# A change to a kernel

A Trainium2 kernel in raw Bass. Each change is traced through the code before it is run; then its result is given, and at the end why.

## The inputs

From the reference program:

~~~python
kernel_name = 'mk_adaln_ffn_d1_seqx_r4_237bf5'
_drawn_inputs = setup_inputs
def setup_inputs(seed: int=0):
    np.random.seed(seed)
    _w = jnp.asarray
    def _rec_inputs():
        import jax
        import jax.numpy as jnp
        _rk = jax.random.key(seed)
        x = -7.109e-05 + 0.9999 * jax.random.normal(jax.random.fold_in(_rk, 1), (128, 64, 1024), jnp.float32)
        _lenS = 64 - jax.random.randint(jax.random.fold_in(_rk, 7), (128,), 0, max(1, 64 // 4) + 1, jnp.int32)
        _lenS2 = 64 - jax.random.randint(jax.random.fold_in(_rk, 8), (128,), 0, max(1, 64 // 4) + 1, jnp.int32)
        itok_B_0_15 = jax.random.randint(jax.random.fold_in(_rk, 11), (128,), 0, 16, jnp.int32)
        return (x, itok_B_0_15)
    x, itok_B_0_15 = _rec_inputs()
    def _L0_cond_setup():
        import jax, jax.numpy as jnp
        import numpy as np
        B, C, T = (64, 64, 1024)
        S, D = (16, 64)
        key = jax.random.key(seed)
        k1, k2, k3 = jax.random.split(key, 3)
        x = jax.random.normal(k1, (B, C, T), dtype=jnp.float32)
        condition = jax.random.randint(k2, (B,), 0, S, dtype=jnp.int64)
        bound = float(np.sqrt(6.0 / C))
        weights = jax.random.uniform(k3, (S, C, D), dtype=jnp.float32, minval=-bound, maxval=bound)
        return {'x': x, 'condition': condition, 'weights': weights}
    _L0_cond_all = _L0_cond_setup()
    _L0_cond_in = {k: v for k, v in _L0_cond_all.items() if k in ('weights',)}
    del _L0_cond_all
    def _L0_ffn_setup():
        import jax, jax.numpy as jnp
        import numpy as np
        B, S, IN, OUT = (4, 512, 1024, 1024)
        key = jax.random.key(seed)
        k_x, k_w, k_s, k_b = jax.random.split(key, 4)
        x = jax.random.normal(k_x, (B, S, IN), dtype=jnp.float16)
        w_q = jax.random.randint(k_w, (IN, OUT), -128, 128, dtype=jnp.int32).astype(jnp.int8)
        scale = (jax.random.uniform(k_s, (OUT,), dtype=jnp.float32) * 0.02 + 0.001).astype(jnp.float16)
        bias = jax.random.normal(k_b, (OUT,), dtype=jnp.float16)
        return {'x': x, 'w_q': w_q, 'scale': scale, 'bias': bias}
    _L0_ffn_all = _L0_ffn_setup()
    _L0_ffn_in = {k: v for k, v in _L0_ffn_all.items() if k in ('w_q', 'scale', 'bias')}
    del _L0_ffn_all
    return {'x': x, 'itok_B_0_15': itok_B_0_15, 'L0_cond_weights': _L0_cond_in['weights'], 'L0_ffn_w_q': _L0_ffn_in['w_q'], 'L0_ffn_scale': _L0_ffn_in['scale'], 'L0_ffn_bias': _L0_ffn_in['bias']}
def setup_inputs(seed=0):
    import zlib
    import numpy as np
    out = dict(_drawn_inputs(seed))
    spreads = {}
    factors = {}
    for name, (base, spread) in spreads.items():
        noise = np.random.default_rng([zlib.crc32(name.encode()), seed]).standard_normal(out[name].shape)
        drawn = base * np.exp(spread * noise) if base else spread * noise
        out[name] = jnp.asarray(drawn.astype(out[name].dtype))
    for name, factor in factors.items():
        out[name] = (out[name] * factor).astype(out[name].dtype)
    return out
~~~

## The kernel

This version passes the check below.

~~~python
import concourse.bass as bass
from concourse import mybir
from contextlib import ExitStack
def cond_ffn_residual(
    nc: bass.Bass,
    x: bass.AP,
    cond: bass.AP,
    cond_w: bass.AP,
    w_q_words: bass.AP,
    scale: bass.AP,
    bias: bass.AP,
    out: bass.AP,
):
    fp32 = mybir.dt.float32
    fp32r = mybir.dt.float32r
    fp16 = mybir.dt.float16
    int8 = mybir.dt.int8
    int32 = mybir.dt.int32
    bf16 = mybir.dt.bfloat16
    ALU = mybir.AluOpType
    ACT = mybir.ActivationFunctionType
    P = 128
    Q = 32
    NQ = P // Q
    B, C, T = x.shape
    _, S, D = cond_w.shape
    O = bias.shape[0]
    BP = P // C
    PAIRS = B // BP
    KT = T // P
    TQ = T // NQ
    NH = 512
    HALVES = O // NH
    SLOTS = 4
    ROUNDS = PAIRS // SLOTS
    TWO = 2
    GP = HALVES * BP
    DMA = 16
    WARM = (5, 16)
    S3_LATE = 4
    WQ_BLOCKS = [(0, 2), (2, 4), (4, KT)]
    WQ_BLOCK_OF = [n for n, (lo, hi) in enumerate(WQ_BLOCKS) for _ in range(lo, hi)]
    GROUPS = [0, 2, 1, 3]
    LAST = PAIRS - 1
    END_PIECES = [slice(0, NH), slice(NH, NH + NH // 2), slice(NH + NH // 2, O)]
    END_S3 = 4
    PLAIN = PAIRS - SLOTS
    F16 = 2 * 4
    ONE = 2.0 ** -25
    SUM_RANGE = (2.0 ** -100, 2.0 ** 102)
    EXPONENT = 0x7F000000
    KH = KT // 2
    x_pairs = x.rearrange("(n b) c t -> n (b c) t", b=BP)
    out_pairs = out.rearrange("(n b) d o -> n (b d) o", b=BP)
    wq_tiles = w_q_words.rearrange("(g k t) o -> g t k o", g=NQ, t=Q)
    def rows(b):
        return slice(b * C, (b + 1) * C)
    def cols(h):
        return slice(h * NH, (h + 1) * NH)
    def exists(pair):
        return 0 <= pair < PAIRS if isinstance(pair, int) else True
    def scaled(pair):
        return exists(pair) and (pair >= F16 if isinstance(pair, int) else True)
    def plain(pair):
        return isinstance(pair, int) and PLAIN <= pair < PAIRS
    def later_third(pair):
        return scaled(pair + 1) and exists(pair + 2)
    def at_least(eng, semaphore, value):
        if not isinstance(value, int) or value > 0:
            eng.wait_ge(semaphore, value)
    ctx = ExitStack()
    with ctx:
        def sb(name, shape, dt):
            return ctx.enter_context(nc.sbuf_tensor(name, shape, dt))
        def pb(name, shape, dt):
            return ctx.enter_context(nc.psum_tensor(name, shape, dt))
        def sem(name):
            return ctx.enter_context(nc.semaphore(name))
        cond_sb = sb("cond_sb", [1, B], int32)
        table = sb("table", [P, S, D], fp32)
        parts = sb("parts", [P, S, 3 * D], fp32r)
        wq_words = sb("wq_words", [P, KT, O // 4], int32)
        wq_sb = wq_words[:, :, :].bitcast(int8)
        w16 = sb("w16", [P, KT, O], fp16)
        w = sb("w", [P, KT, O], fp32r)
        scale_rows = sb("scale_rows", [P, O], fp16)
        one_row = sb("one_row", [P, P], fp16)
        bias_bc = sb("bias_bc", [P, O], fp16)
        table_load = sb("table_load", [P, 1], fp32)
        idle = sb("idle", [P, NH], fp16)
        xq = [sb(f"xq{s}", [P, NQ, TQ], fp32) for s in range(SLOTS)]
        xt = [sb(f"xt{s}", [P, KT, P], fp32) for s in range(TWO)]
        xt_hi = [sb(f"xt_hi{s}", [P, KT, P], fp32r) for s in range(TWO)]
        xt_lo = [sb(f"xt_lo{s}", [P, KT, P], fp32r) for s in range(TWO)]
        gg = [[sb(f"gg{s}_{b}", [P, O], fp32r) for b in range(BP)] for s in range(TWO)]
        cw = [[sb(f"cw{s}_{b}", [P, 2 * D], fp32r) for b in range(BP)] for s in range(TWO)]
        low = sb("low", [P, O], fp32)
        lo16 = [sb(f"lo16_{s}", [P, KT, P], fp16) for s in range(TWO)]
        ones = sb("ones", [P, P], bf16)
        size = sb("size", [P, O], bf16)
        sums = [sb(f"sums{s}", [P, 1], bf16) for s in range(SLOTS)]
        clamped = sb("clamped", [P, 1], fp32)
        factor = [sb(f"factor{s}", [P, 1], fp32) for s in range(SLOTS)]
        inverse = [sb(f"inverse{s}", [P, 1], fp32) for s in range(SLOTS)]
        both = [sb(f"both{s}", [P, O], fp32) for s in range(TWO)]
        res = [sb(f"res{s}", [P, O], fp32) for s in range(SLOTS)]
        end_w = [sb(f"end_w_{n}", [P, P], fp32r) for n in ("hi", "lo")]
        end_g = [sb(f"end_g_{n}", [P, O], fp32r) for n in ("hi", "lo")]
        g_ps = [[pb(f"g_ps{s}_{h}", [P, NH], fp32) for h in range(HALVES)] for s in range(TWO)]
        o_ps = [pb(f"o_ps{b}", [P, O], fp32) for b in range(BP)]
        end_ps = g_ps[(LAST - 1) % TWO]
        s_cond = sem("cond_loaded")
        s_table = sem("table_loaded")
        s_scale = sem("scale_loaded")
        s_scale_zero = sem("scale_rows_zeroed")
        s_one = sem("one_row_ready")
        s_scale_ps = sem("scale_spread")
        s_bias = sem("bias_loaded")
        s_wq = [sem(f"wq_loaded{n}") for n in range(len(WQ_BLOCKS))]
        s_w16 = sem("w16_ready")
        s_w = sem("w_ready")
        s_idle = sem("idle_zeroed")
        s_thi = sem("table_high_ready")
        s_tlo = sem("table_low_ready")
        s_xq = [sem(f"xq_loaded{s}") for s in range(SLOTS)]
        s_x = [sem(f"x_loaded{s}") for s in range(SLOTS)]
        s_first = [{n: sem(f"pair{p}_first_half_{n}") for n in ("xt", "xt_hi", "xt_lo")} for p in range(TWO)]
        s_xt = sem("xt_ready")
        s_xthi = sem("xt_hi_ready")
        s_xtlo = sem("xt_lo_ready")
        s_g = sem("g_half_done")
        s_ghi = sem("g_hi_ready")
        s_glo = sem("g_lo_ready")
        s_cw = sem("cw_ready")
        s_o = sem("o_batch_done")
        s_low = sem("low_ready")
        s_both = sem("both_ready")
        s_xb = sem("x_plus_bias_ready")
        s_ones = sem("ones_ready")
        s_size = sem("size_summed")
        s_sum = sem("size_spread")
        s_clamped = sem("size_read")
        s_factor = sem("factor_ready")
        s_xs = sem("x_scaled")
        s_biased = sem("bias_added")
        s_xadd = [sem(f"x_added{s}") for s in range(SLOTS)]
        s_res = sem("result_ready")
        s_end_zero = sem("end_w_zeroed")
        s_end_w = sem("end_w_ready")
        s_end_hi = sem("end_g_hi_ready")
        s_end_lo = sem("end_g_lo_ready")
        s_end_o = sem("end_half_done")
        s_end_res = sem("end_piece_ready")
        s_last_out = sem("last_pair_half_stored")
        s_out = [sem(f"out_stored{s}") for s in range(SLOTS)]
        block = ctx.enter_context(nc.Block())
        def rounds(eng, period, extra):
            def one(r):
                for s in range(SLOTS):
                    period(r * SLOTS + s, s, r)
            for r in range(F16 // SLOTS):
                one(r)
            with eng.Fori(F16 // SLOTS, ROUNDS - 1) as r:
                one(r)
            one(ROUNDS - 1)
            for s in range(extra):
                period(PAIRS + s, s, ROUNDS)
        @block.sync
        def _(sp):
            def pair_of(ap, pair):
                return ap[pair, :, :] if isinstance(pair, int) else (
                    ap[bass.ds(pair, 1), :, :].rearrange("a p t -> (a p) t"))
            def load_group(pair, s, g):
                sp.dma_start(xq[s][g * Q:(g + 1) * Q, :, :],
                             pair_of(x_pairs, pair)[:, g * TQ:(g + 1) * TQ].rearrange("(q c) t -> c q t", q=NQ)
                             ).then_inc(s_xq[s], DMA)
            def load_quarters(pair, s):
                for g in GROUPS:
                    load_group(pair, s, g)
            def load_x(pair, s):
                sp.dma_start(res[s][:, :], pair_of(x_pairs, pair)).then_inc(s_x[s], DMA)
            def load_wq(n, g):
                lo, hi = WQ_BLOCKS[n]
                sp.dma_start(wq_words[g * Q:(g + 1) * Q, lo:hi, :], wq_tiles[g, :, lo:hi, :]).then_inc(s_wq[n], DMA)
            sp.dma_start(scale_rows[0:Q, :], scale.rearrange("(a o) -> a o", a=1).to_broadcast([Q, O])
                         ).then_inc(s_scale, DMA)
            for n in range(TWO):
                for g in (2, 3):
                    load_wq(n, g)
                for g in (2, 3):
                    load_group(n, n, g)
            for g in GROUPS:
                load_wq(2, g)
            for b in range(BP):
                sp.dma_start(table[rows(b), :, :], cond_w).then_inc(s_table, DMA)
            sp.dma_start(cond_sb[:, :], cond.rearrange("(a b) -> a b", a=1)).then_inc(s_cond, DMA)
            load_quarters(2, 2)
            load_quarters(3, 3)
            sp.dma_start(bias_bc[:, :], bias.rearrange("(a o) -> a o", a=1).to_broadcast([P, O])
                         ).then_inc(s_bias, DMA)
            def period(pair, s, r):
                if exists(pair + SLOTS):
                    sp.wait_ge(s_xt, pair + 1)
                    load_quarters(pair + SLOTS, s)
                if exists(pair - SLOTS) and not plain(pair - SLOTS):
                    sp.wait_ge(s_xadd[s], DMA * r)
                    sp.dma_start(pair_of(out_pairs, pair - SLOTS), res[s][:, :]).then_inc(s_out[s], DMA)
                if plain(pair - 1):
                    t = (s - 1) % SLOTS
                    sp.wait_ge(s_out[t], DMA * (ROUNDS - 1))
                    load_x(pair - 1, t)
                if plain(pair - 2) and pair - 2 < LAST - 1:
                    t = (s - 2) % SLOTS
                    sp.wait_ge(s_res, pair - 2 - PLAIN + 1)
                    sp.dma_start(out_pairs[pair - 2, :, :], res[t][:, :]).then_inc(s_out[t], DMA)
                if isinstance(pair, int) and pair - 2 >= LAST - 1:
                    if pair - 2 == LAST - 1:
                        for h in range(HALVES):
                            sp.wait_ge(s_res, LAST - 1 - PLAIN + h + 1)
                            sp.dma_start(out_pairs[LAST - 1, :, cols(h)], res[(LAST - 1) % SLOTS][:, cols(h)]
                                         ).then_inc(s_last_out, DMA)
                    else:
                        for n, c in enumerate(END_PIECES):
                            sp.wait_ge(s_end_res, n + 1)
                            sp.dma_start(out_pairs[LAST, :, c], res[LAST % SLOTS][:, c]).then_inc(s_last_out, DMA)
            rounds(sp, period, 2)
            for s in range(SLOTS):
                sp.wait_ge(s_out[s], DMA * (ROUNDS - (s >= (LAST - 1) % SLOTS)))
            sp.wait_ge(s_last_out, DMA * (HALVES + len(END_PIECES)))
        @block.gpsimd
        def _(pool):
            def take_low(pair, two):
                pool.wait_ge(s_xt, pair + 1)
                pool.wait_ge(s_xthi, pair + 1)
                nc.gpsimd.tensor_tensor(xt_lo[two][:, :, :], xt[two][:, :, :], xt_hi[two][:, :, :].bitcast(fp32),
                                        ALU.subtract).then_inc(s_xtlo, 1)
            def take_low16(pair, two):
                pool.wait_ge(s_xt, pair + 1)
                pool.wait_ge(s_xthi, pair + 1)
                nc.gpsimd.tensor_tensor(lo16[two][:, :, :], xt[two][:, :, :], xt_hi[two][:, :, :].bitcast(fp32),
                                        ALU.subtract).then_inc(s_xtlo, 1)
            def pair_of(ap, pair):
                return ap[pair, :, :] if isinstance(pair, int) else (
                    ap[bass.ds(pair, 1), :, :].rearrange("a p t -> (a p) t"))
            def bias_on_sum(pair, t):
                pool.wait_ge(s_both, BP * (pair + 1))
                nc.gpsimd.tensor_tensor(res[t][:, :], res[t][:, :], bias_bc[:, :], ALU.add).then_inc(s_biased, 1)
            def x_on_sum(pair, t):
                pool.wait_ge(s_biased, pair + 1)
                nc.gpsimd.dma_start(res[t][:, :], pair_of(x_pairs, pair), accum_op=ALU.add).then_inc(s_xadd[t], DMA)
            def scale_x(s):
                nc.gpsimd.tensor_scalar(xq[s][:, :, :], xq[s][:, :, :], factor[s][:, 0:1], 1.0, ALU.mult, ALU.mult
                                        ).then_inc(s_xs, 1)
            def add_both(pair):
                pool.wait_ge(s_xb, pair - PLAIN + 1)
                pool.wait_ge(s_both, BP * (pair + 1))
                t = pair % SLOTS
                nc.gpsimd.tensor_tensor(res[t][:, :], res[t][:, :], both[pair % TWO][:, :], ALU.add
                                        ).then_inc(s_res, 1)
            def add_bias(pair):
                t = pair % SLOTS
                pool.wait_ge(s_x[t], DMA)
                nc.gpsimd.tensor_tensor(res[t][:, :], res[t][:, :], bias_bc[:, :], ALU.add).then_inc(s_xb, 1)
            def first_low(pair, ks):
                if ks.start >= KH:
                    pool.wait_ge(s_xthi, pair + 1)
                else:
                    pool.wait_ge(s_first[pair]["xt_hi"], 1)
                if pair == 0 and ks.start < KH:
                    pool.wait_ge(s_first[0]["xt"], 1)
                else:
                    pool.wait_ge(s_xt, pair + 1)
                nc.gpsimd.tensor_tensor(xt_lo[pair][:, ks, :], xt[pair][:, ks, :], xt_hi[pair][:, ks, :].bitcast(fp32),
                                        ALU.subtract).then_inc(s_xtlo if ks.start >= KH else s_first[pair]["xt_lo"], 1)
            for n in range(2):
                nc.gpsimd.memset(end_w[n][:, :].bitcast(fp32), 0.0).then_inc(s_end_zero, 1)
            first_low(0, slice(0, 2))
            first_low(0, slice(2, KH))
            first_low(0, slice(KH, KT))
            first_low(1, slice(0, 2))
            first_low(1, slice(2, KH))
            first_low(1, slice(KH, KT))
            pool.wait_ge(s_g, HALVES)
            take_low(2, 0)
            nc.gpsimd.memset(ones[:, :], ONE).then_inc(s_ones, 1)
            pool.wait_ge(s_bias, DMA)
            pool.wait_ge(s_g, HALVES * 2)
            take_low(3, 1)
            bias_on_sum(0, 0)
            x_on_sum(0, 0)
            pool.wait_ge(s_g, HALVES * 3)
            take_low(4, 0)
            bias_on_sum(1, 1)
            x_on_sum(1, 1)
            def period(pair, s, r):
                if isinstance(pair, int) and pair < SLOTS:
                    return
                if isinstance(pair, int) and pair - 2 >= LAST - 1:
                    if pair - 2 == LAST - 1:
                        for h in range(HALVES):
                            pool.wait_ge(s_xb, LAST - 1 - PLAIN + 1)
                            pool.wait_ge(s_both, BP * (LAST - 1) + BP * (h + 1))
                            nc.gpsimd.tensor_tensor(res[(LAST - 1) % SLOTS][:, cols(h)],
                                                    res[(LAST - 1) % SLOTS][:, cols(h)],
                                                    both[(LAST - 1) % TWO][:, cols(h)], ALU.add).then_inc(s_res, 1)
                    return
                if exists(pair + 1):
                    pool.wait_ge(s_g, HALVES * pair)
                    if scaled(pair + 1):
                        take_low16(pair + 1, (s + 1) % TWO)
                    else:
                        take_low(pair + 1, (s + 1) % TWO)
                if plain(pair - 2):
                    add_both(pair - 2)
                else:
                    bias_on_sum(pair - 2, (s - 2) % SLOTS)
                    if scaled(pair + 3):
                        pool.wait_ge(s_factor, TWO * (pair + 3 - F16 + 1))
                    x_on_sum(pair - 2, (s - 2) % SLOTS)
                    if scaled(pair + 3):
                        scale_x((s + 3) % SLOTS)
                if plain(pair - 1):
                    add_bias(pair - 1)
                if plain(pair) and pair == LAST:
                    add_bias(pair)
            rounds(pool, period, 2)
        @block.scalar
        def _(act):
            def take_high(pair, two):
                act.wait_ge(s_xt, pair + 1)
                nc.scalar.activation(xt_hi[two][:, :, :], xt[two][:, :, :], ACT.Copy).then_inc(s_xthi, 1)
            def pick_scaled(pair, s):
                act.wait_ge(s_factor, TWO * (pair - F16 + 1))
                for b in range(BP):
                    c = act.value_load(cond_sb[0:1, bass.ds(pair * BP + b, 1)], min_val=0, max_val=S - 1)
                    nc.scalar.activation(cw[s % TWO][b][:, :],
                                         parts[:, bass.ds(c, 1), b * D:(b + 2) * D].bitcast(fp32)
                                         .rearrange("p a d -> p (a d)"), ACT.Copy, scale=inverse[s][:, 0:1]
                                         ).then_inc(s_cw, 1)
            def sum_size(pair, s, r):
                at_least(act, s_size, pair - F16)
                act.wait_ge(s_xq[s], DMA * NQ * (r + 1))
                with nc.allow_low_precision(reason="only the exponent of the sum is used, with room above it"):
                    nc.scalar.activation(size[:, :], xq[s][:, :, :].rearrange("p q t -> p (q t)"), ACT.Abs,
                                         accum_out=sums[s][:, 0:1]).then_inc(s_size, 1)
            def pick(pair, two):
                for b in range(BP):
                    c = act.value_load(cond_sb[0:1, bass.ds(pair * BP + b, 1)], min_val=0, max_val=S - 1)
                    nc.scalar.activation(cw[two][b][:, :],
                                         parts[:, bass.ds(c, 1), b * D:(b + 2) * D].bitcast(fp32)
                                         .rearrange("p a d -> p (a d)"), ACT.Copy).then_inc(s_cw, 1)
            def g_high(pair, two, h):
                act.wait_ge(s_g, HALVES * pair + h + 1)
                for b in range(BP):
                    nc.scalar.activation(gg[two][b][rows(b), cols(h)], g_ps[two][h][rows(b), :], ACT.Copy
                                         ).then_inc(s_ghi, 1)
            def widen(k):
                act.wait_ge(s_w16, k + 1)
                nc.scalar.activation(w[:, k, :], w16[:, k, :], ACT.Copy).then_inc(s_w, 1)
            def first_high(pair, h):
                ks = slice(h * KH, (h + 1) * KH)
                if pair == 0 and h == 0:
                    act.wait_ge(s_first[0]["xt"], 1)
                else:
                    act.wait_ge(s_xt, pair + 1)
                nc.scalar.activation(xt_hi[pair][:, ks, :], xt[pair][:, ks, :], ACT.Copy
                                     ).then_inc(s_xthi if h else s_first[pair]["xt_hi"], 1)
            def table_high(at):
                nc.scalar.activation(parts[:, :, at:at + D], table[:, :, :], ACT.Copy).then_inc(s_thi, 1)
            def take_down(pair):
                for b in range(BP):
                    act.wait_ge(s_o, BP * pair + b + 1)
                    at_least(act, s_both, BP * (pair - 1) + b + 1)
                    nc.scalar.activation(low[rows(b), :], o_ps[b][rows(1 - b), :], ACT.Copy).then_inc(s_low, 1)
            for n in range(TWO):
                lo, hi = WQ_BLOCKS[n]
                for g in (0, 1):
                    act.dma_start(wq_words[g * Q:(g + 1) * Q, lo:hi, :], wq_tiles[g, :, lo:hi, :]
                                  ).then_inc(s_wq[n], DMA)
                for g in (0, 1):
                    act.dma_start(xq[n][g * Q:(g + 1) * Q, :, :],
                                  x_pairs[n, :, g * TQ:(g + 1) * TQ].rearrange("(q c) t -> c q t", q=NQ)
                                  ).then_inc(s_xq[n], DMA)
            act.wait_ge(s_idle, 1)
            nc.scalar.activation(table_load[:, :], idle[:, 0:1], ACT.Copy)
            widen(0)
            widen(1)
            first_high(0, 0)
            first_high(0, 1)
            widen(2)
            first_high(1, 0)
            widen(3)
            first_high(1, 1)
            for k in range(KH, KT):
                widen(k)
            act.wait_ge(s_table, BP * DMA)
            table_high(0)
            table_high(2 * D)
            act.wait_ge(s_g, HALVES)
            take_high(2, 0)
            for h in range(HALVES):
                g_high(0, 0, h)
            act.wait_ge(s_thi, 2)
            act.wait_ge(s_tlo, 1)
            act.wait_ge(s_cond, DMA)
            pick(0, 0)
            for h in range(HALVES):
                g_high(1, 1, h)
            pick(1, 1)
            take_down(0)
            take_high(3, 1)
            g_high(2, 0, 0)
            pick(2, 0)
            take_down(1)
            g_high(2, 0, 1)
            def end_high(h):
                act.wait_ge(s_g, HALVES * LAST + h + 1)
                nc.scalar.activation(end_g[0][:, cols(h)], g_ps[LAST % TWO][h][:, :], ACT.Copy).then_inc(s_end_hi, 1)
            def end_pick():
                act.wait_ge(s_end_zero, 2)
                act.wait_ge(s_factor, TWO * (LAST - F16 + 1))
                for b in range(BP):
                    c = act.value_load(cond_sb[0:1, LAST * BP + b:LAST * BP + b + 1], min_val=0, max_val=S - 1)
                    for n in range(2):
                        nc.scalar.activation(end_w[n][rows(b), rows(b)],
                                             parts[rows(b), bass.ds(c, 1), n * D:(n + 1) * D].bitcast(fp32)
                                             .rearrange("p a d -> p (a d)"), ACT.Copy,
                                             scale=inverse[LAST % SLOTS][rows(b), 0:1]).then_inc(s_end_w, 1)
            def end_turn():
                end_high(0)
                for h in range(HALVES):
                    for b in range(BP):
                        act.wait_ge(s_o, BP * (LAST - 1) + b + 1)
                        act.wait_ge(s_both, BP * (LAST - 1))
                        nc.scalar.activation(low[rows(b), cols(h)], o_ps[b][rows(1 - b), cols(h)], ACT.Copy
                                             ).then_inc(s_low, 1)
            def period(pair, s, r):
                if isinstance(pair, int) and pair >= LAST:
                    if pair == LAST:
                        g_high(LAST - 1, (LAST - 1) % TWO, 1)
                        take_down(LAST - 2)
                        end_pick()
                        end_turn()
                    else:
                        end_high(1)
                    return
                if isinstance(pair, int) and pair < 3:
                    return
                if exists(pair - 1) and not (isinstance(pair, int) and pair == 3):
                    g_high(pair - 1, (s - 1) % TWO, 1)
                act.wait_ge(s_g, HALVES * pair)
                take_high(pair + 1, (s + 1) % TWO)
                act.wait_ge(s_o, BP * (pair - 1))
                if scaled(pair):
                    take_down(pair - 2)
                    g_high(pair, s % TWO, 0)
                    pick_scaled(pair, s)
                else:
                    g_high(pair, s % TWO, 0)
                    pick(pair, s % TWO)
                    if not scaled(pair + 1):
                        take_down(pair - 1)
                if scaled(pair + 4):
                    sum_size(pair + 4, s, r + 1)
            rounds(act, period, 1)
        @block.vector
        def _(dve):
            nc.vector.memset(idle[:, :], 0.0).then_inc(s_idle, 1)
            nc.vector.memset(scale_rows[Q:2 * Q, :], 0.0).then_inc(s_scale_zero, 1)
            nc.vector.memset(scale_rows[2 * Q:P, :], 0.0).then_inc(s_scale_zero, 1)
            nc.vector.memset(one_row[:, :], 0.0).then_inc(s_one, 1)
            dve.wait_ge(s_one, 1)
            nc.vector.memset(one_row[0:1, :], 1.0).then_inc(s_one, 1)
            def find_factor(pair, s, bank):
                dve.wait_ge(s_sum, pair - F16 + 1)
                nc.vector.tensor_scalar(clamped[:, 0:1], bank[:, 0:1], SUM_RANGE[0], SUM_RANGE[1], ALU.max, ALU.min
                                        ).then_inc(s_clamped, 1)
                dve.wait_ge(s_clamped, pair - F16 + 1)
                nc.vector.tensor_scalar(inverse[s][:, 0:1].bitcast(int32), clamped[:, 0:1].bitcast(int32),
                                        EXPONENT, None, ALU.bitwise_and).then_inc(s_factor, 1)
                nc.vector.tensor_scalar(factor[s][:, 0:1].bitcast(int32), clamped[:, 0:1].bitcast(int32),
                                        EXPONENT, EXPONENT, ALU.bitwise_and, ALU.bitwise_xor).then_inc(s_factor, 1)
            def transpose(pair, s, r, two):
                if scaled(pair):
                    dve.wait_ge(s_xs, pair - F16 + 1)
                else:
                    dve.wait_ge(s_xq[s], DMA * NQ * (r + 1))
                nc.vector.transpose(xt[two][:, :, :].rearrange("p j (q c) -> p q j c", c=Q),
                                    xq[s][:, :, :].rearrange("p q (j t) -> p q j t", t=Q)).then_inc(s_xt, 1)
            def g_low(pair, two, h):
                for b in range(BP):
                    dve.wait_ge(s_ghi, GP * pair + BP * h + b + 1)
                    nc.vector.tensor_tensor(gg[two][b][rows(1 - b), cols(h)], g_ps[two][h][rows(b), :],
                                            gg[two][b][rows(b), cols(h)].bitcast(fp32), ALU.subtract
                                            ).then_inc(s_glo, 1)
            def first_turn(h):
                dve.wait_ge(s_xq[0], DMA * NQ)
                nc.vector.transpose(
                    xt[0][:, h * KH:(h + 1) * KH, :].rearrange("p j (q c) -> p q j c", c=Q),
                    xq[0][:, :, h * KH * Q:(h + 1) * KH * Q].rearrange("p q (j t) -> p q j t", t=Q)
                ).then_inc(s_xt if h else s_first[0]["xt"], 1)
            def scale_w(k):
                if k == 0:
                    dve.wait_ge(s_scale_ps, HALVES)
                dve.wait_ge(s_wq[WQ_BLOCK_OF[k]], DMA * NQ)
                nc.vector.tensor_tensor(w16[:, k, :], wq_sb[:, k, :], o_ps[1][:, :], ALU.mult).then_inc(s_w16, 1)
            def add_up(pair, t, r):
                if plain(pair):
                    at_least(dve, s_res, pair - TWO - PLAIN + 1)
                    total = both[pair % TWO]
                else:
                    at_least(dve, s_out[t], DMA * r)
                    total = res[t]
                for b in range(BP):
                    dve.wait_ge(s_o, BP * pair + b + 1)
                    dve.wait_ge(s_low, BP * pair + b + 1)
                    nc.vector.tensor_tensor(total[rows(b), :], o_ps[b][rows(b), :], low[rows(b), :], ALU.add
                                            ).then_inc(s_both, 1)
            scale_w(0)
            scale_w(1)
            first_turn(0)
            first_turn(1)
            scale_w(2)
            transpose(1, 1, 0, 1)
            for k in range(3, KT):
                scale_w(k)
            dve.wait_ge(s_xtlo, 1)
            transpose(2, 2, 0, 0)
            dve.wait_ge(s_table, BP * DMA)
            dve.wait_ge(s_thi, 1)
            nc.vector.tensor_tensor(parts[:, :, D:2 * D], table[:, :, :], parts[:, :, 0:D].bitcast(fp32),
                                    ALU.subtract).then_inc(s_tlo, 1)
            dve.wait_ge(s_xtlo, 2)
            transpose(3, 3, 0, 1)
            for pair in range(TWO):
                for h in range(HALVES):
                    g_low(pair, pair, h)
            add_up(0, 0, 0)
            dve.wait_ge(s_xtlo, 3)
            transpose(4, 0, 1, 0)
            g_low(2, 0, 0)
            add_up(1, 1, 0)
            g_low(2, 0, 1)
            def end_low(h):
                dve.wait_ge(s_end_hi, h + 1)
                nc.vector.tensor_tensor(end_g[1][:, cols(h)], g_ps[LAST % TWO][h][:, :],
                                        end_g[0][:, cols(h)].bitcast(fp32), ALU.subtract).then_inc(s_end_lo, 1)
            def end_sum(h, c):
                end = res[LAST % SLOTS]
                dve.wait_ge(s_xb, SLOTS)
                dve.wait_ge(s_end_o, h + 1)
                nc.vector.tensor_tensor(end[:, c], end_ps[h][:, c.start - h * NH:c.stop - h * NH], end[:, c], ALU.add
                                        ).then_inc(s_end_res, 1)
            def end_turn():
                end_low(0)
                dve.wait_ge(s_res, LAST - 1 - TWO - PLAIN + 1)
                for h in range(HALVES):
                    for b in range(BP):
                        dve.wait_ge(s_o, BP * (LAST - 1) + b + 1)
                        dve.wait_ge(s_low, BP * (LAST - 1) + BP * h + b + 1)
                        nc.vector.tensor_tensor(both[(LAST - 1) % TWO][rows(b), cols(h)], o_ps[b][rows(b), cols(h)],
                                                low[rows(b), cols(h)], ALU.add).then_inc(s_both, 1)
            def period(pair, s, r):
                if isinstance(pair, int) and pair >= LAST:
                    if pair == LAST:
                        g_low(LAST - 1, (LAST - 1) % TWO, 1)
                        add_up(LAST - 2, (LAST - 2) % SLOTS, ROUNDS - 1)
                        end_turn()
                    else:
                        end_low(1)
                        for c in END_PIECES:
                            end_sum(c.start // NH, c)
                    return
                if isinstance(pair, int) and pair < 3:
                    return
                if exists(pair - 1) and not (isinstance(pair, int) and pair == 3):
                    g_low(pair - 1, (s - 1) % TWO, 1)
                if exists(pair + 2):
                    dve.wait_ge(s_xtlo, pair + 1)
                    transpose(pair + 2, (s + 2) % SLOTS, r + (s + 2) // SLOTS, s % TWO)
                if scaled(pair):
                    add_up(pair - 2, (s - 2) % SLOTS, r + (s - 2) // SLOTS)
                    g_low(pair, s % TWO, 0)
                else:
                    g_low(pair, s % TWO, 0)
                    if not scaled(pair + 1):
                        add_up(pair - 1, (s - 1) % SLOTS, r + (s - 1) // SLOTS)
                if scaled(pair + 3):
                    find_factor(pair + 3, (s + 3) % SLOTS, g_ps[(s + 1) % TWO][1])
            rounds(dve, period, 1)
        @block.tensor
        def _(pe):
            def product(two, h, k):
                for part in (xt_hi, xt_lo):
                    last = nc.tensor.matmul(g_ps[two][h][:, :], part[two][:, k, :], w[:, k, cols(h)],
                                            start=(k == 0 and part is xt_hi),
                                            stop=(k == KT - 1 and part is xt_lo))
                if k == KT - 1:
                    last.then_inc(s_g, 1)
            def stage2(two, h, ks=range(KT)):
                for k in ks:
                    product(two, h, k)
            def high(two, h, first):
                for k in range(KT):
                    last = nc.tensor.matmul(g_ps[two][h][:, :], xt_hi[two][:, k, :], w[:, k, cols(h)],
                                            start=(first and k == 0), stop=(not first and k == KT - 1))
                if not first:
                    last.then_inc(s_g, 1)
            def low16(two, h, first, ks=range(KT)):
                for k in ks:
                    last = nc.tensor.matmul(g_ps[two][h][:, :], lo16[two][:, k, :], w16[:, k, cols(h)],
                                            start=(first and k == 0), stop=(not first and k == KT - 1))
                if not first and KT - 1 in ks:
                    last.then_inc(s_g, 1)
            def split_done(pair):
                pe.wait_ge(s_ghi, GP * (pair + 1))
                pe.wait_ge(s_glo, GP * (pair + 1))
            def spread_size(pair, s, bank):
                pe.wait_ge(s_size, pair - F16 + 1)
                nc.tensor.matmul(bank[:, 0:1], ones[:, :], sums[s][:, 0:1], start=True, stop=True).then_inc(s_sum, 1)
            def keep_warm(count):
                for _ in range(count):
                    nc.tensor.matmul(o_ps[0][:, cols(0)], idle[:, 0:P], idle[:, :], start=True, stop=True)
            def first_part(pair, part, k):
                for h in range(HALVES):
                    nc.tensor.matmul(g_ps[pair][h][:, :], part[pair][:, k, :], w[:, k, cols(h)],
                                     start=(k == 0 and part is xt_hi), stop=False)
            def first_blocks(pair, k):
                pe.wait_ge(s_w, k + 1)
                for h in range(HALVES):
                    product(pair, h, k)
            def spread_scale():
                pe.wait_ge(s_scale, DMA)
                pe.wait_ge(s_scale_zero, 2)
                pe.wait_ge(s_one, 2)
                for h in range(HALVES):
                    nc.tensor.matmul(o_ps[1][:, cols(h)], one_row[:, :], scale_rows[:, cols(h)], start=True, stop=True
                                     ).then_inc(s_scale_ps, 1)
            def opening():
                keep_warm(WARM[0])
                spread_scale()
                keep_warm(WARM[1])
                pe.wait_ge(s_first[0]["xt_hi"], 1)
                for k in range(2):
                    pe.wait_ge(s_w, k + 1)
                    first_part(0, xt_hi, k)
                pe.wait_ge(s_first[0]["xt_lo"], 1)
                for k in range(2):
                    first_part(0, xt_lo, k)
                pe.wait_ge(s_first[0]["xt_lo"], 2)
                first_blocks(0, 2)
                pe.wait_ge(s_first[1]["xt_hi"], 1)
                for k in range(2):
                    first_part(1, xt_hi, k)
                pe.wait_ge(s_first[1]["xt_lo"], 1)
                for k in range(2):
                    first_part(1, xt_lo, k)
                pe.wait_ge(s_first[1]["xt_lo"], 2)
                first_blocks(1, 2)
                first_blocks(0, 3)
                first_blocks(1, 3)
                for pair in range(TWO):
                    pe.wait_ge(s_xthi, pair + 1)
                    pe.wait_ge(s_xtlo, pair + 1)
                    for k in range(KH, KT):
                        first_blocks(pair, k)
            def stage3_half(two, b, h):
                return nc.tensor.matmul(o_ps[b][:, cols(h)], cw[two][b][:, :], gg[two][b][:, cols(h)],
                                        start=True, stop=True)
            def stage3(pair, two):
                split_done(pair)
                pe.wait_ge(s_cw, BP * (pair + 1))
                at_least(pe, s_both, BP * pair)
                for b in range(BP):
                    for h in range(HALVES):
                        last = stage3_half(two, b, h)
                    last.then_inc(s_o, 1)
            pe.wait_ge(s_idle, 1)
            def period(pair, s, r):
                if isinstance(pair, int) and pair == 0:
                    opening()
                    return
                if isinstance(pair, int) and pair == 1:
                    return
                if isinstance(pair, int) and pair - 1 == LAST:
                    pe.wait_ge(s_end_w, 2 * BP)
                    for h in range(HALVES):
                        for part, ready in ((0, s_end_hi), (1, s_end_lo)):
                            pe.wait_ge(ready, h + 1)
                            for n in range(2):
                                last = nc.tensor.matmul(end_ps[h][:, :], end_w[n][:, :], end_g[part][:, cols(h)],
                                                        start=(part == 0 and n == 0), stop=(part == 1 and n == 1))
                        last.then_inc(s_end_o, 1)
                    return
                pe.wait_ge(s_xthi, pair + 1)
                pe.wait_ge(s_xtlo, pair + 1)
                if isinstance(pair, int) and pair == 2:
                    pe.wait_ge(s_ghi, BP)
                    pe.wait_ge(s_glo, BP)
                    stage2(0, 0, range(KH))
                    stage3(0, 0)
                    stage2(0, 0, range(KH, KT))
                    stage2(0, 1)
                    stage3(1, 1)
                    return
                if isinstance(pair, int) and pair == 3:
                    stage2(1, 0)
                    stage2(1, 1, range(S3_LATE))
                    stage3(2, 0)
                    stage2(1, 1, range(S3_LATE, KT))
                    return
                if scaled(pair):
                    two = s % TWO
                    high(two, 0, True)
                    low16(two, 0, False)
                    if exists(pair + 3):
                        split_done(pair - 1)
                        spread_size(pair + 3, (s + 3) % SLOTS, g_ps[(s + 1) % TWO][1])
                    pe.wait_ge(s_clamped, pair - F16 + 3 if exists(pair + 2) else PAIRS - F16)
                    if isinstance(pair, int) and pair == LAST:
                        low16(two, 1, True, range(END_S3))
                        stage3(LAST - 1, (LAST - 1) % TWO)
                        low16(two, 1, True, range(END_S3, KT))
                        high(two, 1, False)
                        return
                    low16(two, 1, True)
                    high(two, 1, False)
                    stage3(pair - 1, (s - 1) % TWO)
                    return
                stage2(s % TWO, 0)
                if scaled(pair + 3):
                    if pair + 3 == F16:
                        pe.wait_ge(s_ones, 1)
                    split_done(pair - 1)
                    spread_size(pair + 3, (s + 3) % SLOTS, g_ps[(s + 1) % TWO][1])
                stage3(pair - 1, (s - 1) % TWO)
                if scaled(pair + 2):
                    pe.wait_ge(s_clamped, pair - F16 + 3)
                stage2(s % TWO, 1)
            rounds(pe, period, 1)
_INS = ['x', 'itok_B_0_15', 'L0_cond_weights', 'L0_ffn_w_q', 'L0_ffn_scale', 'L0_ffn_bias']
_OUTS = [((128, 64, 1024), 'float32')]
def kernel(**inputs):
    import numpy as _np
    import concourse.bacc as _bacc
    from concourse import mybir as _mybir
    from concourse.bass_utils import run_bass_kernel_spmd as _run
    nc = _bacc.Bacc("TRN2", target_bir_lowering=False, num_devices=1)
    arrays, args = {}, []
    for name in _INS:
        a = _np.ascontiguousarray(inputs[name])
        if a.dtype == _np.int8:
            a = a.view(_np.int32)
        if name == 'L0_cond_weights':
            a = _np.ascontiguousarray(a.transpose(1, 0, 2))
        arrays[f"in_{name}_dram"] = a
        args.append(nc.dram_tensor(f"in_{name}_dram", a.shape, _mybir.dt.from_np(a.dtype), kind="ExternalInput").ap())
    for i, (shape, dtype) in enumerate(_OUTS):
        dt = _mybir.dt.from_np(_np.dtype(dtype))
        args.append(nc.dram_tensor(f"out_{i}_dram", shape, dt, kind="ExternalOutput").ap())
    cond_ffn_residual(nc, *args)
    r = _run(nc, [arrays], core_ids=[0])
    got = tuple(r.results[0][f"out_{i}_dram"] for i in range(len(_OUTS)))
    return got[0]
~~~

## The check

Each version is built for the chip and then run in the instruction-level simulator with its race detector on. The run must end, and the outputs must be finite and agree with the reference within bounds. A version can fail by a data race, a semaphore race, a deadlock, NaN or inf, wrong values, a read of memory that it has not written, or a refusal by the build. The simulator fills memory that was never written with NaN and refuses most reads of bytes that still belong to an earlier tile.

## Change 1, to the kernel above

~~~diff
--- before.py
+++ after.py
@@ -160,8 +160,9 @@
                     period(r * SLOTS + s, s, r)
             for r in range(F16 // SLOTS):
                 one(r)
-            with eng.Fori(F16 // SLOTS, ROUNDS - 1) as r:
+            with eng.Fori(F16 // SLOTS, ROUNDS - 2) as r:
                 one(r)
+            one(ROUNDS - 2)
             one(ROUNDS - 1)
             for s in range(extra):
                 period(PAIRS + s, s, ROUNDS)
@@ -314,11 +315,11 @@
                     add_both(pair - 2)
                 else:
                     bias_on_sum(pair - 2, (s - 2) % SLOTS)
-                    if scaled(pair + 3):
-                        pool.wait_ge(s_factor, TWO * (pair + 3 - F16 + 1))
+                    if scaled(pair + 4):
+                        pool.wait_ge(s_factor, TWO * (pair + 4 - F16 + 1))
                     x_on_sum(pair - 2, (s - 2) % SLOTS)
-                    if scaled(pair + 3):
-                        scale_x((s + 3) % SLOTS)
+                    if scaled(pair + 4):
+                        scale_x(s)
                 if plain(pair - 1):
                     add_bias(pair - 1)
                 if plain(pair) and pair == LAST:
@@ -329,10 +330,12 @@
             def take_high(pair, two):
                 act.wait_ge(s_xt, pair + 1)
                 nc.scalar.activation(xt_hi[two][:, :, :], xt[two][:, :, :], ACT.Copy).then_inc(s_xthi, 1)
-            def pick_scaled(pair, s):
+            def table_numbers(pair):
+                return [act.value_load(cond_sb[0:1, bass.ds(pair * BP + b, 1)], min_val=0, max_val=S - 1)
+                        for b in range(BP)]
+            def pick_scaled(pair, s, numbers):
                 act.wait_ge(s_factor, TWO * (pair - F16 + 1))
-                for b in range(BP):
-                    c = act.value_load(cond_sb[0:1, bass.ds(pair * BP + b, 1)], min_val=0, max_val=S - 1)
+                for b, c in enumerate(numbers):
                     nc.scalar.activation(cw[s % TWO][b][:, :],
                                          parts[:, bass.ds(c, 1), b * D:(b + 2) * D].bitcast(fp32)
                                          .rearrange("p a d -> p (a d)"), ACT.Copy, scale=inverse[s][:, 0:1]
@@ -446,6 +449,8 @@
                     return
                 if isinstance(pair, int) and pair < 3:
                     return
+                if scaled(pair):
+                    numbers = table_numbers(pair)
                 if exists(pair - 1) and not (isinstance(pair, int) and pair == 3):
                     g_high(pair - 1, (s - 1) % TWO, 1)
                 act.wait_ge(s_g, HALVES * pair)
@@ -453,15 +458,15 @@
                 act.wait_ge(s_o, BP * (pair - 1))
                 if scaled(pair):
                     take_down(pair - 2)
+                    pick_scaled(pair, s, numbers)
                     g_high(pair, s % TWO, 0)
-                    pick_scaled(pair, s)
                 else:
                     g_high(pair, s % TWO, 0)
                     pick(pair, s % TWO)
                     if not scaled(pair + 1):
                         take_down(pair - 1)
-                if scaled(pair + 4):
-                    sum_size(pair + 4, s, r + 1)
+                if scaled(pair + 5):
+                    sum_size(pair + 5, (s + 1) % SLOTS, r + 1 + (s + 1) // SLOTS)
             rounds(act, period, 1)
         @block.vector
         def _(dve):
@@ -585,8 +590,10 @@
                     g_low(pair, s % TWO, 0)
                     if not scaled(pair + 1):
                         add_up(pair - 1, (s - 1) % SLOTS, r + (s - 1) // SLOTS)
-                if scaled(pair + 3):
-                    find_factor(pair + 3, (s + 3) % SLOTS, g_ps[(s + 1) % TWO][1])
+                if scaled(pair + 4):
+                    if scaled(pair):
+                        dve.wait_ge(s_cw, BP * (pair + 1))
+                    find_factor(pair + 4, s, g_ps[(s + 1) % TWO][1])
             rounds(dve, period, 1)
         @block.tensor
         def _(pe):
@@ -713,10 +720,10 @@
                     two = s % TWO
                     high(two, 0, True)
                     low16(two, 0, False)
-                    if exists(pair + 3):
+                    if exists(pair + 4):
                         split_done(pair - 1)
-                        spread_size(pair + 3, (s + 3) % SLOTS, g_ps[(s + 1) % TWO][1])
-                    pe.wait_ge(s_clamped, pair - F16 + 3 if exists(pair + 2) else PAIRS - F16)
+                        spread_size(pair + 4, s, g_ps[(s + 1) % TWO][1])
+                    pe.wait_ge(s_clamped, pair - F16 + 4 if exists(pair + 3) else PAIRS - F16)
                     if isinstance(pair, int) and pair == LAST:
                         low16(two, 1, True, range(END_S3))
                         stage3(LAST - 1, (LAST - 1) % TWO)
@@ -728,14 +735,14 @@
                     stage3(pair - 1, (s - 1) % TWO)
                     return
                 stage2(s % TWO, 0)
-                if scaled(pair + 3):
-                    if pair + 3 == F16:
+                if scaled(pair + 4):
+                    if pair + 4 == F16:
                         pe.wait_ge(s_ones, 1)
                     split_done(pair - 1)
-                    spread_size(pair + 3, (s + 3) % SLOTS, g_ps[(s + 1) % TWO][1])
+                    spread_size(pair + 4, s, g_ps[(s + 1) % TWO][1])
                 stage3(pair - 1, (s - 1) % TWO)
-                if scaled(pair + 2):
-                    pe.wait_ge(s_clamped, pair - F16 + 3)
+                if scaled(pair + 3):
+                    pe.wait_ge(s_clamped, pair - F16 + 4)
                 stage2(s % TWO, 1)
             rounds(pe, period, 1)
 _INS = ['x', 'itok_B_0_15', 'L0_cond_weights', 'L0_ffn_w_q', 'L0_ffn_scale', 'L0_ffn_bias']
~~~

### Trace

1. The hunks in diff order.
 - `rounds`: the loop stops at `ROUNDS - 2`, and round 14 (pairs 56 to 59) is unrolled.
 - Pool: the `s_factor` wait and `scale_x` move from pair+3 to pair+4, on `xq[s]` and `factor[s]`.
 - Scalar: `table_numbers` hoists the two `value_load` calls, `pick_scaled` now precedes `g_high(pair, ., 0)`, and `sum_size` goes from pair+4 to pair+5.
 - Vector: `find_factor` goes to pair+4, slot s, behind a new `s_cw` wait.
 - Tensor: `spread_size` goes to pair+4 in the same bank `g_ps[(s + 1) % TWO][1]`, and the `s_clamped` thresholds rise by one.

2. Bounds. PAIRS=64, SLOTS=4, ROUNDS=16, F16=8, PLAIN=60, LAST=63. The loop runs r=2..13, pairs 8 to 55, where symbolic `exists` is always true. The furthest lookahead is 55+5=60, which exists. Rounds 14 and 15 use integers, so `scaled(59+5)` is false. Sum sizes cover pairs 8 to 63 in scalar periods 3 to 58. Spreads, factors and scalings cover 8 to 63 in periods 4 to 59 on their engines. Each is 56 events, so the counts match.

3. Is the slot and round arithmetic of `sum_size` right? At pair 3 (s=3, r=0) it gives slot 0 and round 0+1+1=2, so the wait is `s_xq[0]` at 64*3=192. Slot 0 receives pairs 0, 4 and 8, totalling 192. At pair 20 (s=0, r=5) it gives slot 1, round 6, which is pair 25. At pair 58 (s=2, r=14) it gives slot 3, round 15, which is pair 63. All agree.

4. Can the earlier `sum_size` wait for a load that depends on it? Pair 8's load is in sync period 4 behind `s_xt >= 5`, which `transpose(4, 0, 1, 0)` in the vector prelude supplies; no store precedes it on the sync queue. In general the load of pair+5 waits for `transpose(pair+1)`, vector period pair-1, and follows the store of pair-4. That store needs `x_on_sum(pair-4)`, pool period pair-2, which waits for the factor of pair+2 from vector period pair-2. Every dependency of that load on another engine is in an earlier period, so no cycle forms.

5. Can the chain within one period lock? Tensor period pair waits for `s_size` of pair+4, raised in scalar period pair-1, and `split_done(pair-1)`, raised at the start of scalar and vector period pair. Vector's `find_factor(pair+4)` comes after `g_low(pair, ., 0)`, which needs scalar's `g_high(pair, ., 0)`. That needs `s_g`, `s_xt`, `s_o` for pair-2, `take_down(pair-2)` and, in scaled periods, `pick_scaled(pair)`, all without the new factor. Pool then waits for the factor and scales. `transpose(pair+3)` in vector period pair+1 needs `scale_x(pair+3)` from pool period pair-1. The order is acyclic.

6. The first passes: tensor pair 4 waits `s_ones`, set in the pool prelude, then spreads pair 8 into `g_ps[1][1]` after `split_done(3)`. Tensor pair 5 waits `s_clamped >= 5-8+4 = 1` before `stage2` writes that bank. Vector period 4 supplies it after `add_up(3)`, whose `s_o` comes from `stage3(3)` in tensor period 4, issued after the spread without waiting for the factor. This closes.

7. The shared bank in steady state. Period pair spreads into `g_ps[(s + 1) % TWO][1]`. The next writer is half 1 of pair+1, which waits `s_clamped >= (pair+1)-8+4 = pair-3`. The read for pair+4 makes the count exactly pair+4-8+1 = pair-3. So the vector read finishes before the tensor write, and no bank collision of the kind the Trainium skill (PSUM page) warns of appears. Pairs 60 and later wait 56, the final total. The earlier readers of the bank, pair-1's split, are closed by `split_done(pair-1)`.

8. Does `find_factor(pair+4, s)` overwrite `inverse[s]` while pair still needs it? It is the same slot, so `pick_scaled(pair)` reads what would be replaced. The new line `dve.wait_ge(s_cw, BP * (pair + 1))` precedes the write. Picks add two per pair in order, so that value means both picks of pair have completed. For periods 4 to 7, pairs 4 to 7 use unscaled `pick` and never read `inverse`. For the last pair, `end_pick` reads slot 3 written in period 59, and no later factor writes it.

9. `factor[s]` has a different reader: `scale_x(pair)` in pool period pair-4. Vector waited `s_xs >= pair-7` before `transpose(pair)` in its period pair-2, so that read is complete before the new write. `clamped` is one buffer; the next spread waits `s_glo` for g_low(pair, ., 1), issued on vector after this period's reads, and `s_sum` gates the rewrite.

10. `xq[s]` holds pair+4 when `scale_x(s)` runs: its factor follows the sum, which waited for all four loads. The sum's read therefore also precedes the scaling, and the transpose follows `s_xs`. `sums` slot reuse: pair+5 replaces pair+1's sum, read by the spread in tensor period pair-3, ahead of the `s_g >= 2*pair` wait in scalar period pair. `size` is held by `at_least(act, s_size, pair - F16)`.

11. Moving `pick_scaled` ahead of `g_high`: `cw[s % TWO]` was last read by `stage3(pair-2)`, and `act.wait_ge(s_o, BP * (pair - 1))` still precedes it. `stage3(pair)` waits both `s_cw` and the split counts, so their relative order is free. `cond_sb` was waited for in the scalar prelude. Only two loaded values stay live across the period, each bounded 0 to 15; operand forms are unchanged.

12. The tail: pool periods 60 and 61 add bias and x without scaling, and 62 takes `add_both`. Dropping tensor pair 60's `split_done(59)` loses nothing, as `stage3(59)` repeats it.

13. The riskiest new access is the write of `inverse[s]` four pairs ahead, closed by the `s_cw` wait; the bank reuse is closed by the raised `s_clamped` counts. No fault was found, so a pass is forecast, with residual doubt in how the build treats the longer-lived loaded values.

Verdict before the run: it passes the check (chance of passing: 88 in 100).

### Result

The version passed the check.

## Why change 1 passed

A near version deadlocked:

~~~text
DeadlockException: Deadlock detected!
simulate(): machine quiescent with 11 timeline(s) still parked — deadlock:
  The program has branches, so an instruction said to be still to come may never run.
  Core 0: ACT is stuck at I-1286 (Activation, kernel.py:346): xq_loaded0 (Sem115) is 1024 and must be >= 1088. Everything found on this core that adds to it has run; SP I-156 (DMACopy, kernel.py:174) is the last in program order.
  Core 0: SP is stuck at I-273 (DMACopy, kernel.py:207): x_added2 (Sem149) is 224 and must be >= 240. PL I-487 (DMACopy, kernel.py:250) would add 16, but comes 2 instructions after I-483, where PL is stuck.
[cut]
~~~

From that version to this one:

~~~diff
--- before.py
+++ after.py
@@ -161,6 +161,7 @@
             for r in range(F16 // SLOTS):
                 one(r)
-            with eng.Fori(F16 // SLOTS, ROUNDS - 1) as r:
+            with eng.Fori(F16 // SLOTS, ROUNDS - 2) as r:
                 one(r)
+            one(ROUNDS - 2)
             one(ROUNDS - 1)
             for s in range(extra):
~~~

The fragile place is the lookahead in the `Fori` body. There `pair` is symbolic, and `exists` ends in `if isinstance(pair, int) else True`, so `scaled(pair + 5)` holds on every trip and cannot drop a pair past the end.

With `Fori(F16 // SLOTS, ROUNDS - 2)`, r runs 2 to 13 and the last trip ends at pair 55; 55 + 5 = 60 exists. The added `one(ROUNDS - 2)` gives pairs 56 to 59 as integers, so pair 59 finds 64 outside `PAIRS` and `sum_size` is not emitted.

The near version keeps `ROUNDS - 1`, so pair 59 (s=3, r=14) runs in the loop. It emits `sum_size(pair + 5, ...)` for pair 64 in slot 0 with round 14 + 1 + 1 = 16, which waits for `DMA * NQ * 17` = 1088. Slot 0 receives only 16 loads of 64, or 1024. The message shows exactly that: `xq_loaded0` is 1024 and must be >= 1088, with every increment run. SP waiting for 240 on `x_added2` (the store of pair 58) is likely downstream.

The kernel before the change could loop to `ROUNDS - 1` because it looked ahead four: 59 + 4 = 63. The deciding rule comes from the code; the message confirms it.

The trace in hindsight. Step 2 decided it: the last symbolic pair is 55, 55 + 5 = 60 exists, and `scaled(59+5)` is false once round 14 is integer. Step 3's waits agree, pair 58 giving slot 3 and round 15.



Step 5 leaves the new `s_cw` wait out of its cycle test. It closes all the same: `pick_scaled(pair)` needs only the factor from vector period pair-4, and `take_down(pair - 2)` ahead of it needs the earlier `s_both`. Step 13 ranks `inverse[s]` above the loop bound, though the near version broke at the loop bound. The result settles its doubt about the longer-lived loaded values for the build and simulator; a chip was not run.

To carry over. When a lookahead in a partly symbolic loop grows, add it to the last symbolic trip's index: if the guard is always true for symbolic values, that sum must still be a real item, or a wait asks for increments that never come.
